# A change to a kernel

A Trainium2 kernel in raw Bass. Each change is traced through the code before it is run; then its result is given, and at the end why.

## The inputs

From the reference program:

~~~python
kernel_name = 'mk_adj_ffn_d2_adj_r2_3c74ca'
~~~

The reference program's inputs, by name, type and shape:

~~~text
x: float32 [128, 64, 128]
adj: int32 [128, 64, 64]
nodemask: float32 [128, 64]
L0_gnn_weight: float32 [3, 128, 128]
L0_gnn_w_ih: float32 [384, 128]
L0_gnn_w_hh: float32 [384, 128]
L0_gnn_b_ih: float32 [384]
L0_gnn_b_hh: float32 [384]
L0_ffn_Wg: float32 [8, 128]
L0_ffn_bg: float32 [8]
L0_ffn_W1: float32 [8, 512, 128]
L0_ffn_b1: float32 [8, 512]
L0_ffn_W2: float32 [8, 128, 512]
L0_ffn_b2: float32 [8, 128]
L1_gnn_W_fwd: float32 [128, 128]
L1_gnn_W_bwd: float32 [128, 128]
L1_gnn_W_loop: float32 [128, 128]
L1_gnn_Wg_fwd: float32 [128, 128]
L1_gnn_Wg_bwd: float32 [128, 128]
L1_gnn_Wg_loop: float32 [128, 128]
L1_gnn_b_fwd: float32 [39, 128]
L1_gnn_b_bwd: float32 [39, 128]
L1_gnn_b_loop: float32 [1, 128]
L1_gnn_bg_fwd: float32 [39, 128]
L1_gnn_bg_bwd: float32 [39, 128]
L1_gnn_bg_loop: float32 [1, 128]
L1_ffn_Wr: float32 [128, 8]
L1_ffn_br: float32 [8]
L1_ffn_ln_g: float32 [8, 128]
L1_ffn_ln_b: float32 [8, 128]
L1_ffn_W1: float32 [8, 128, 512]
L1_ffn_b1: float32 [8, 512]
L1_ffn_W2: float32 [8, 512, 128]
L1_ffn_b2: float32 [8, 128]
~~~

## The kernel

This version passes the check below. Parts that the changes do not touch are left out, as marked.

~~~python
import math
from contextlib import ExitStack
import concourse.bass as bass
from concourse import mybir
F32 = mybir.dt.float32
F16 = mybir.dt.float16
I32 = mybir.dt.int32
ALU = mybir.AluOpType
ACT = mybir.ActivationFunctionType
AX_X = mybir.AxisListType.X
P = 128
NODES = 64
E = 8
HID = 512
CH = HID // P
LAYERS = 3
QUAD = 4
GT = 4
GW = GT * P
BLK = 512
HALF = BLK // 2
RING = 3
ROW = 2 * P + 8
EARLY = 5 * RING
CARRY = 4
# ... lines 26 to 40 left out
def program(nc, ins, out):
    TOK = ins["x"].shape[0] * NODES
    NT = TOK // P
    NG = NT // GT
# ... lines 45 to 47 left out
    NBLK = FULL + HALVES // 2
# ... lines 49 to 51 left out
    with ExitStack() as ctx:
        def sb(name, shape, dt, c=ctx):
            return c.enter_context(nc.sbuf_tensor(name, shape, dt))
        CAP = TOK + BLK
        DUMP = E * CAP
        slots = [nc.dram_tensor(f"slots{m}", [DUMP + BLK, ROW // 2], I32).ap() for m in range(2)]
        kept = [nc.dram_tensor(f"kept{m}", [P, 2 * E * HID], F16).ap() for m in range(2)]
        second = nc.dram_tensor("second", [P, 2 * E * HID], F16).ap()
        results = [nc.dram_tensor(f"results{m}", [2 * TOK, P], F32).ap() for m in range(2)]
        X = sb("X", [P, NT, P], F32)
        ADJ = sb("ADJ", [P, NT, NODES], I32)
        MASK = sb("MASK", [P, NT, P], F16)
        W1 = sb("W1", [P, 2, E * HID], F16)
        W2 = sb("W2", [P, 2, E * CH * P], F16)
        EMPTY = W1[:, 0, 0:GT * ROW].rearrange("p (r c) -> p r c", r=GT)
        ROWS32 = sb("ROWS", [P, NT, ROW // 2], I32)
        ROWS = ROWS32[:, :, :].bitcast(F16)
        ident = sb("ident", [P, P], F16)
        identf = sb("identf", [P, P], F32)
        before = sb("before", [P, P], F16)
# ... lines 72 to 74 left out
        mhalf = sb("mhalf", [P, 3 * GT], F32)
        revidx = sb("revidx", [P, E], F32)
        WHH = sb("WHH", [P, 2, 3 * P], F16)
        WIH = sb("WIH", [P, LAYERS, 2, 3 * P], F16)
# ... lines 79 to 88 left out
        WGATE = sb("WGATE", [P, 2, 2, E], F16)
        VT = sb("VT", [P, 112], F32)
# ... lines 91 to 93 left out
        S = sb("S", [P, NT, E], F32)
        prob = sb("prob", [P, NT], F32)
        pos = sb("pos", [P, 2, NT], I32)
        owner = sb("owner", [P, FULL + HALVES], I32)
        general = sb("general", [P, 1], I32)
        CARRIED_1 = 2 * (NT - QUAD * GT)
        CARRIED_2 = sum(relational_sends(NG))
# ... lines 101 to 104 left out
        sent = [[ctx.enter_context(nc.semaphore(f"sent{m}_{part}")) for part in ("early", "late")] for m in range(2)]
# ... lines 106 to 108 left out
        phase(nc, (gated_graph, ins, k, sent[0][0]),
              (experts, k, "1", ACT.Relu, C_B1A, C_B2, 0, sent[0], CARRIED_1))
        phase(nc, (relational, ins, k, sent[1][0]),
              (experts, k, "2", ACT.Gelu, C_B1B, C_B2 + E, 1, sent[1], CARRIED_2))
        combine(nc, k)
def phase(nc, *parts):
    had = list(nc.free_semaphores)
    with ExitStack() as keep:
        over = keep.enter_context(nc.semaphore("over"))
        block = keep.enter_context(nc.Block(no_gpsimd_drain=True))
        for n, (run, *args) in enumerate(parts):
# ... lines 120 to 123 left out
    with nc.Block(no_gpsimd_drain=True) as block:
        @block.gpsimd
        def _(pool):
            first = used[0]
            for a, b in zip(used, used[1:] + [None]):
                if b != a + 1:
                    pool.sem_clear(range(first, a + 1))
                    first = b
# ... lines 132 to 150 left out
def tiles_of(buf, t, n):
    return buf[:, bass.ds(t, n), :]
# ... lines 153 to 156 left out
def part_norm(dve, k, x_of, st, mv, sems, n, var=None):
# ... lines 158 to 168 left out
    dve.tensor_scalar(mv[:, :, 1] if var is None else var, mv[:, :, 1], EPS, None, ALU.add).then_inc(var_done, 1)
def root(pool, k, mv, rstd, sems, n, var=None):
    pool.wait_ge(sems[2], n)
    pool.tensor_tensor(rstd[:, :], mv[:, :, 1] if var is None else var, k["mhalf"][:, 0:GT], ALU.pow).then_inc(sems[3], 1)
def finish_norm(dve, x_of, out_of, mv, rstd, sems, n):
    dve.wait_ge(sems[3], n)
    for q in range(GT):
        i = dve.tensor_scalar(out_of(q), x_of(q), mv[:, q, 0:1], rstd[:, q:q + 1], ALU.subtract, ALU.mult)
    i.then_inc(sems[4], 1)
def lo_part(dve, out, src, hi):
    return dve.scalar_tensor_tensor(out=out, in0=src, scalar=AS, in1=hi, op0=ALU.mult, op1=ALU.subtract)
def opening(nc, block, keep, over, ins, k):
    X, ADJ, MASK, ROWS, NG, NT, NBLK = (k[n] for n in ("X", "ADJ", "MASK", "ROWS", "NG", "NT", "NBLK"))
    banks, VT, ident, identf = k["banks"], k["VT"], k["ident"], k["identf"]
    W = (k["W1"], k["W2"])
    PARTS, WIDE, LOADS = 4, E * HID // 4, 4
    with ExitStack() as ctx:
        def sb(name, shape):
            return [ctx.enter_context(nc.sbuf_tensor(f"n_{name}{p}", shape, F32)) for p in range(2)]
        def one(name, shape, dt=F32):
            return ctx.enter_context(nc.sbuf_tensor("n_" + name, shape, dt))
        def sem(name):
            return keep.enter_context(nc.semaphore("n_" + name))
        norm, st, mv, rstd = sb("norm", [P, GT, P]), sb("st", [P, GT, 6]), sb("mv", [P, GT, 2]), sb("rstd", [P, GT])
        stage, SPL = sb("stage", [P, E * HID]), one("split", [P, 2, E * HID], F16)
        rbf, wr, gbf = one("rbf", [1, 2 * P]), one("wr", [P, E]), one("gbf", [P, 2, E])
        free = MASK[:, :, :].rearrange("p t d -> p (t d)").bitcast(F32)
        V = free[:, 0:P]
        SM = free[:, P:16 * P].rearrange("p (n d) -> p n d", d=P)
        ST = free[:, 16 * P:28 * P].rearrange("p (n d) -> p n d", d=P)
        prod = k["W2"][:, :, :].rearrange("p s n -> p (s n)").bitcast(F32)[:, 0:18 * P].rearrange("p (n d) -> p n d", n=6)
        EMPTY = k["EMPTY"]
        lns = [sem(n) for n in ("stats", "aggr", "var", "rstd", "norm")]
        x_in = [sem(f"x_in{n}") for n in range(LOADS)]
        hi, lo, loaded, adj_in, consts, consts_0, chain = (
            sem(n) for n in ("hi", "lo", "small_in", "adj_in", "consts", "consts_0", "chain"))
        small_ps, small_sb, small_done, mask_zero, empty_set, empty_out = (
            sem(n) for n in ("small_ps", "small_sb", "small_done", "mask_zero", "empty_set", "empty_out"))
# ... lines 207 to 211 left out
        def _(sp):
# ... lines 213 to 218 left out
            for n, w in enumerate(("loop", "fwd", "bwd")):
# ... lines 220 to 228 left out
            for m in range(2):
                small(V[k["C_B2"] + m * E:k["C_B2"] + (m + 1) * E, :], ins[f"L{m}_ffn_b2"])
            small(rbf[:, 0:P], ins["L1_gnn_b_loop"])
            small(rbf[:, P:2 * P], ins["L1_gnn_bg_loop"])
# ... lines 233 to 238 stand in the diff
                         ins["L0_ffn_W2"].rearrange("e d h -> d e h")).then_inc(w_in[1], 16)
            sp.wait_ge(empty_set, 1)
            for slots in k["slots"]:
                sp.dma_start(slots[k["DUMP"]:k["DUMP"] + BLK, :].rearrange("(p r) c -> p (r c)", p=P),
                             flat(EMPTY[:, :, :]).bitcast(I32)).then_inc(empty_out, 16)
# ... lines 244 to 249 stand in the diff
            pool.memset(k["before"][:, :], 0.0).then_inc(consts_0, 1)
            pool.memset(k["ones"][:, :], 1.0)
            pool.memset(k["mhalf"][:, :], -0.5)
            pool.memset(k["ones16"][:, :], AS).then_inc(consts, 1)
            pool.wait_ge(consts_0, 4)
            pool.memset(EMPTY[:, :, 2 * P:2 * P + 2].bitcast(F32), 4.0 * NT * P)
            pool.memset(EMPTY[:, :, 2 * P + 6:2 * P + 8].bitcast(F32), -1.0).then_inc(empty_set, 1)
            for m in (ident, identf):
                pool.affine_select(out=m[:, :], in_=m[:, :], compare_op=ALU.not_equal, fill=1.0, base=0,
# ... lines 259 to 266 left out
            pool.iota(k["marks"][:, :], pattern=[[BLK, NT * P // BLK]], base=0, channel_multiplier=0,
# ... lines 268 to 270 left out
            pool.iota(k["ROWS32"][:, :, P:P + 1].bitcast(F32), pattern=[[1, NT], [1, 1]], base=NT * P,
                      channel_multiplier=NT, allow_small_or_imprecise_dtypes=True)
            for g in range(NG):
                root(pool, k, mv[g % 2], rstd[g % 2], lns, g + 1)
# ... lines 275 to 280 stand in the diff
            pe.wait_ge(loaded, NSMALL)
            pe.transpose(banks[0][:, 0:k["NV"]], V[0:k["NV"], :], identf[0:k["NV"], 0:k["NV"]]).then_inc(small_ps, 1)
            for n, src in enumerate([0, 1, 2, 3, 4, 5, 6, 7, 8, 12, 13, 14]):
                pe.transpose(banks[1 + n // 4][:, n % 4 * P:(n % 4 + 1) * P], SM[:, src, :],
# ... lines 285 to 303 left out
        def _(act):
            def his(g, p):
                act.wait_ge(lns[4], g + 1)
                act.activation(tiles_of(ROWS, GT * g, GT)[:, :, 0:P], norm[p][:, :, :], ACT.Copy, scale=AS).then_inc(hi, 1)
# ... lines 308 to 335 left out
            for n in range(LOADS):
                t = slice(n * NT // LOADS, (n + 1) * NT // LOADS)
                act.dma_start(X[:, t, :], k["x_v"][:, t, :]).then_inc(x_in[n], 16)
            act.dma_start(ADJ[:, :, :], k["adj_v"]).then_inc(adj_in, 16)
# ... lines 340 to 353 left out
        def _(dve):
# ... lines 355 to 359 left out
            def split(hi, lo, src, scale):
                link(dve.tensor_scalar(hi, src, scale, None, ALU.mult))
                return dve.scalar_tensor_tensor(out=lo, in0=src, scalar=scale, in1=hi, op0=ALU.mult, op1=ALU.subtract)
            def stats(g, p):
                if g % (NG // LOADS) == 0:
                    dve.wait_ge(x_in[g // (NG // LOADS)], 16)
                part_norm(dve, k, lambda q: tile_of(X, GT * g + q), st[p], mv[p], lns, g + 1)
            def norms(g, p):
                wait_from(dve, hi, g - 1)
                finish_norm(dve, lambda q: tile_of(X, GT * g + q), lambda q: norm[p][:, q, :], mv[p], rstd[p], lns, g + 1)
            def los(g, p):
                dve.wait_ge(hi, g + 1)
                rows = tiles_of(ROWS, GT * g, GT)
                lo_part(dve, rows[:, :, P:2 * P], norm[p][:, :, :], rows[:, :, 0:P]).then_inc(lo, 1)
# ... lines 374 to 404 left out
            for s in range(NG + 2):
# ... lines 406 to 414 left out
                    small_biases()
                if s == 6:
                    small_products()
                if s == 7:
# ... lines 419 to 429 stand in the diff
            return ctx.enter_context(nc.sbuf_tensor(tag + "_" + name, shape, dt))
        def sem(name):
            return keep.enter_context(nc.semaphore(tag + "_" + name))
        wide = sb("wide", [P, 6 * T * E]) if room is None else room
        part = lambda a, n: wide[:, a * T * E:(a + n) * T * E]
        pair = lambda a: part(a, 2).rearrange("p (c t e) -> p c t e", c=2, e=E)
        single = lambda a: part(a, 1).rearrange("p (t e) -> p t e", e=E)
# ... lines 437 to 442 left out
        self.chain, self.picked, self.gapped, self.ranked, self.weighed, self.placed = (
            sem(n) for n in ("chain", "picked", "gapped", "ranked", "weighed", "placed"))
# ... lines 445 to 457 left out
def first_choice(dve, k, R, t0, T):
    link = linked(dve, R)
    S, revidx = tiles_of(k["S"], t0, T), by_expert(k["revidx"][:, :], T)
    tmp, hot, rest = R.tmp[:, 0, 0:T, :], R.hot[:, 0, 0:T, :], R.rest[:, 0:T, :]
    who = tag_of(k, t0, T, 3)
    link(dve.tensor_reduce(R.top[0][:, 0:T], S, AX_X, ALU.max))
    link(dve.tensor_tensor(tmp, S, by_tile(R.top[0][:, 0:T], T), ALU.is_equal))
    link(dve.tensor_tensor(tmp, tmp, revidx, ALU.mult))
    link(dve.tensor_reduce(who, tmp, AX_X, ALU.max))
    link(dve.tensor_tensor(hot, revidx, who.to_broadcast([P, T, E]), ALU.is_equal))
    link(dve.scalar_tensor_tensor(out=rest, in0=hot, scalar=-BIG, in1=S, op0=ALU.mult, op1=ALU.add))
    link(dve.tensor_reduce(R.top[1][:, 0:T], rest, AX_X, ALU.max))
    dve.tensor_tensor(R.gap[:, 0:T], R.top[0][:, 0:T], R.top[1][:, 0:T], ALU.subtract).then_inc(R.gapped, 1)
def second_choice(dve, k, R, T):
    link = linked(dve, R)
    revidx = by_expert(k["revidx"][:, :], T)
    tmp, hot, rest = R.tmp[:, 1, 0:T, :], R.hot[:, 1, 0:T, :], R.rest[:, 0:T, :]
    link(dve.tensor_tensor(tmp, rest, by_tile(R.top[1][:, 0:T], T), ALU.is_equal))
    link(dve.tensor_tensor(tmp, tmp, revidx, ALU.mult))
    link(dve.tensor_reduce(R.second[:, 0:T], tmp, AX_X, ALU.max))
    link(dve.tensor_tensor(hot, revidx, by_tile(R.second[:, 0:T], T), ALU.is_equal))
    dve.tensor_tensor(R.both[:, 0:T, :], R.hot[:, 0, 0:T, :], hot, ALU.add).then_inc(R.picked, 1)
def weigh(act, k, R, b, t0, T):
    act.wait_ge(R.gapped, b + 1)
    act.activation(k["prob"][:, t0:t0 + T], R.gap[:, 0:T], ACT.Sigmoid, scale=1 / PS)
    act.activation(tag_of(k, t0, T, 1), R.gap[:, 0:T].rearrange("p (t o) -> p t o", o=1), ACT.Sigmoid, scale=-1 / PS)\
        .then_inc(R.weighed, 1)
def ranks_of(bank, T):
    return bank[:, 0:(T + 1) * E].rearrange("p (t e) -> p t e", e=E)
def rank(pe, k, R, b, T, bank):
    pe.wait_ge(R.picked, b + 1)
    o = ranks_of(bank, T)
    pe.matmul(o[:, 0:T, :], k["before"][:, :], R.both[:, 0:T, :], start=True, stop=False, skip_group_check=True)
    for t in range(T):
        i = pe.matmul(o[:, t + 1:T + 1, :], k["ones"][:, :], R.both[:, t:t + 1, :].to_broadcast([P, T - t, E]),
                      start=False, stop=t == T - 1, skip_group_check=True)
    i.then_inc(R.ranked, 1)
def place(dve, k, R, b, t0, T, bank):
    link = linked(dve, R)
    o, base, slot, tmp = ranks_of(bank, T), k["base"], R.slot[:, 0:T, :], R.tmp[:, :, 0:T, :]
    dve.wait_ge(R.ranked, b + 1)
    link(dve.tensor_tensor(slot, o[:, 0:T, :], by_expert(base[:, :], T), ALU.add))
    link(dve.tensor_tensor(base[:, :], o[:, T, :], base[:, :], ALU.add))
    link(dve.tensor_tensor(tmp, R.hot[:, :, 0:T, :],
                           slot.rearrange("p (o t) e -> p o t e", o=1).to_broadcast([P, 2, T, E]), ALU.mult))
    dve.wait_ge(R.weighed, b + 1)
    dve.tensor_tensor(tag_of(k, t0, T, 2), k["prob"][:, t0:t0 + T].rearrange("p (t o) -> p t o", o=1),
                      tag_of(k, t0, T, 1), ALU.subtract)
    link(dve.tensor_reduce(R.row[:, :, 0:T], tmp, AX_X, ALU.add))
    dve.tensor_copy(k["pos"][:, :, t0:t0 + T], R.row[:, :, 0:T]).then_inc(R.placed, 1)
def send(pool, k, slots, sem, n):
    t, c = n // 2, n % 2
    pool.indirect_dma_start(
        out=slots, out_offset=bass.IndirectOffsetOnAxis(ap=k["pos"][:, c, t:t + 1], axis=0),
        in_=k["ROWS32"][:, t, :], in_offset=None).then_inc(sem, 16)
class Blocks:
    def __init__(self, nc, ctx, keep, k, tag, room=None):
        def sb(name, shape):
            return ctx.enter_context(nc.sbuf_tensor(tag + "_" + name, shape, F32))
        N, M = max(EARLY, k["HALVES"]), k["NT"] * P // BLK
# ... lines 518 to 524 left out
        self.chain = keep.enter_context(nc.semaphore(tag + "_blocks"))
        self.links = 0
def whole_blocks(dve, k, B, more, op):
    link = linked(dve, B)
    M = k["NT"] * P // BLK
# ... lines 530 to 548 left out
    each = BLK // size
# ... lines 550 to 584 left out
def late_table(dve, k, B, done):
    link = linked(dve, B)
    taken, M = k["taken"], k["NT"] * P // BLK
# ... lines 588 to 606 left out
def gated_graph(nc, block, keep, over, ins, k, sent):
    X, MASK, ROWS, WHH, WIH, ADJ, S = (k[n] for n in ("X", "MASK", "ROWS", "WHH", "WIH", "ADJ", "S"))
    W2, VT, WGATE, NT = (k[n] for n in ("W2", "VT", "WGATE", "NT"))
    ident, gru_b, banks = k["ident"], k["gru_b"], k["banks"]
    QUADS = k["NG"] // QUAD
    PER = LAYERS * QUAD
    T = QUAD * GT
    LAST = PER * QUADS
    SEND0, SENDS = 9, 3
    PIECES = 8
    with ExitStack() as ctx:
        def sb(name, shape, dt):
            return ctx.enter_context(nc.sbuf_tensor(name, shape, dt))
        def sem(name):
            return keep.enter_context(nc.semaphore("a_" + name))
        four, two = range(QUAD), range(2)
        H = [sb(f"a_H{p}", [P, GW], F32) for p in four]
        hT_room = [sb(f"a_hT{p}", [P, 2, GW], F16) for p in range(QUAD + 1)]
        R, Z, Y = ([sb(f"a_{n}{j}", [P, GW], F32) for j in two] for n in ("R", "Z", "Y"))
        TT = [sb(f"a_TT{j}", [P, GW], F32) for j in two]
        tok = [sb(f"a_tok{p}", [P, 2, GT, P], F16) for p in four]
        agg = [sb(f"a_agg{j}", [P, 2, GW], F16) for j in two]
        norm = [sb(f"a_norm{j}", [P, GT, P], F32) for j in two]
        xT = [sb(f"a_xT{j}", [P, 2, GW], F16) for j in two]
        st, mv = ([sb(f"a_{n}{j}", [P, GT, w], F32) for j in two] for n, w in (("st", 6), ("mv", 2)))
        rstd = [sb(f"a_rstd{j}", [P, GT], F32) for j in two]
# ... lines 633 to 640 left out
        turned = [sem(f"turned{j}") for j in two]
        h_turned = [sem(f"h_turned{j}") for j in four]
        late_ps, late_sb = sem("late_ps"), sem("late_sb")
        lns = [sem(n) for n in ("stats", "aggr", "var", "rstd", "norm")]
        s_hi, s_lo, s_ps, score = (sem(n) for n in ("s_hi", "s_lo", "s_ps", "score"))
# ... lines 646 to 648 left out
        piece_in, piece_out = [sem(f"piece_in{j}") for j in four], [sem(f"piece_out{j}") for j in two]
        b_ps, gain_set, piece_hi, piece_lo, b_new = (sem(n) for n in ("b_ps", "gain_set", "piece_hi", "piece_lo", "b_new"))
        gain = sb("a_gain", [P, E], F32)
        spare = W2[:, :, :].rearrange("p s n -> p (s n)").bitcast(F32)
        n_q = 6 * T * E
        Q = Route(nc, ctx, keep, k, "q", T, spare[:, 0:n_q])
        B = Blocks(nc, ctx, keep, k, "q", spare[:, n_q:])
        raw = [spare[:, (4 + j) * HID:(5 + j) * HID] for j in four]
        cut = [sb(f"a_cut{j}", [P, 2, HID], F16)[:, :, :] for j in two]
        N_PIECE = 2 * E
        AG, TR, EB, SC = banks[0:4]
# ... lines 660 to 672 left out
        def _(sp):
# ... lines 674 to 678 left out
            def keep(i):
                e = i % E
                sp.dma_start(k["kept"][i // E].rearrange("p (s n) -> p s n", s=2)[:, :, e * HID:(e + 1) * HID],
# ... lines 682 to 688 left out
            def turn_start(g):
                it, p = g // QUAD, g % QUAD
                wait_from(sp, end_ps, g - QUAD)
                for q in range(GT):
                    sp.dma_start_transpose(hT(it, p)[:, :, q * P:(q + 1) * P], tile_of(ROWS, GT * g + q)[:, 0:2 * P])\
                        .then_inc(h_turned[g % QUAD], 16)
            sp.dma_start(k["second"], W2[:, :, :].rearrange("p s n -> p (s n)")).then_inc(second_kept, 16)
# ... lines 696 to 701 stand in the diff
                if i + 4 < N_PIECE:
# ... lines 703 to 709 stand in the diff
                for p in four:
                    turn(QUAD * it + p)
                if it + 2 < QUADS:
                    turn_start(QUAD * (it + 2))
            for j in two:
                sp.wait_ge(piece_out[j], 16 * (N_PIECE // 2))
        @block.tensor
        def _(pe):
# ... lines 718 to 723 left out
            def aggregate(m, it, l, p):
# ... lines 725 to 727 left out
                for q in range(GT):
                    t = GT * (QUAD * it + p) + q
                    for s in range(2):
                        h = tok[p][:, s, q, :] if l else tile_of(ROWS, t)[:, s * P:(s + 1) * P]
                        i = pe.matmul(AG[:, q * P:(q + 1) * P], h, tile_of(MASK, t),
# ... lines 733 to 749 left out
            def end(it, p):
                pe.wait_ge(h_lo, PER * it + PER - QUAD + p + 1)
                wait_from(pe, x_new, QUAD * it + p)
                if p == 0:
                    wait_from(pe, score, QUAD * it)
# ... lines 755 to 768 left out
            def scores(g):
# ... lines 770 to 773 left out
                wait_from(pe, score, g - 1)
                if g % QUAD == 0:
                    if g:
                        pe.wait_ge(Q.placed, g // QUAD)
# ... lines 778 to 786 left out
            def router(it, s):
                if 4 <= s < 4 + QUAD:
                    scores(QUAD * it + s - 4)
                if s == SEND0:
                    rank(pe, k, Q, it, T, SC)
# ... lines 792 to 805 left out
            def step(m, it, l, p):
# ... lines 807 to 836 left out
                if m < LAST and it:
                    router(it - 1, m % PER)
# ... lines 839 to 847 left out
            late = lambda p: scores(QUAD * (QUADS - 1) + p)
            late_turn(0)
            for p in four[1:]:
                late_turn(p)
                late(p - 1)
            late(QUAD - 1)
            router(QUADS - 1, SEND0)
        @block.scalar
        def _(act):
# ... lines 857 to 862 left out
            def back(count, p):
# ... lines 864 to 888 left out
            def his(g):
                act.wait_ge(lns[4], g + 1)
                act.activation(tiles_of(ROWS, GT * g, GT)[:, :, 0:P], norm[g % 2][:, :, :], ACT.Copy, scale=AS)\
# ... lines 892 to 896 left out
            def router(it, s):
                if 2 <= s < 2 + QUAD:
                    his(QUAD * it + s - 2)
                if s == 8:
                    weigh(act, k, Q, it, T * it, T)
# ... lines 902 to 908 left out
            def step(m, it, l, p):
                if m >= 2:
                    new(m - 2)
                if l:
                    back(2 * QUAD * it + QUAD * (l - 1) + p + 1, p)
# ... lines 914 to 945 left out
        def _(dve):
# ... lines 947 to 996 left out
            def scores(g):
                dve.wait_ge(s_ps, g + 1)
                dve.tensor_tensor(tiles_of(S, GT * g, GT), SB[g % 2][:, 0:GT * E].rearrange("p (q e) -> p q e", e=E),
                                  k["gate_b"][:, 0:1, :].to_broadcast([P, GT, E]), ALU.add).then_inc(score, 1)
# ... lines 1001 to 1023 left out
            def router(it, s):
                g = QUAD * it + s
                if 2 <= s < 2 + QUAD:
                    los(g - 2)
                if 1 <= s < 1 + QUAD:
                    norms(g - 1)
                if s < QUAD:
                    stats(g)
                if 4 <= s < 4 + QUAD:
                    scores(g - 4)
                if s == 7:
                    if it == 0:
                        dve.wait_ge(second_kept, 16)
                    dve.wait_ge(score, QUAD * it + QUAD)
                    first_choice(dve, k, Q, T * it, T)
                if s == 8:
                    second_choice(dve, k, Q, T)
                if s == SEND0:
                    place(dve, k, Q, it, T * it, T, SC)
                if s == SEND0 + 1 and it == QUADS - 2:
                    dve.wait_ge(Q.placed, it + 1)
                    early_table(dve, k, B, tabled)
# ... lines 1046 to 1097 left out
            dve.wait_ge(score, QUAD * QUADS)
# ... lines 1099 to 1102 left out
        def _(pool):
            def norm_root(g):
                root(pool, k, mv[g % 2], rstd[g % 2], lns, g + 1)
            def pass_on(b, i):
                if i == 0:
                    pool.wait_ge(Q.placed, b + 1)
# ... lines 1109 to 1129 left out
def experts(nc, block, keep, over, k, tag, func, b1_col, b2_col, m, sent, first):
    W1, W2, VT, owner, banks, identf = (k[n] for n in ("W1", "W2", "VT", "owner", "banks", "identf"))
    NBLK, NT, start_row, end_row, owned = (k[n] for n in ("NBLK", "NT", "start_row", "end_row", "owned"))
    FULL = k["FULL"]
    slots = k["slots"][m]
    x_rows = slots.bitcast(F16)
    N_EARLY, N_ALL = 2 * (NT - QUAD * GT), 2 * NT
    with ExitStack() as ctx:
        def sb(name, shape, dt):
            return ctx.enter_context(nc.sbuf_tensor("e" + tag + name, shape, dt))
        def sem(name):
            return keep.enter_context(nc.semaphore("e" + tag + name))
        ring = range(RING)
        label = sb("label", [P, NBLK * GT, 4], I32)
        chosen, part = (sb(n, [P, 2 * RING, GT // 2], F32) for n in ("chosen", "part"))
# ... lines 1145 to 1174 left out
        def parts(b):
            if isinstance(b, int) and b >= FULL:
                return [(2 * b - FULL + h, slice(h * HALF, (h + 1) * HALF)) for h in range(2)]
            return [(b, slice(0, BLK))]
# ... lines 1179 to 1188 left out
        def _(sp):
            def load(b):
                found = []
                for h, (at, cols) in enumerate(parts(b)):
# ... lines 1193 to 1198 left out
            def read_tags(b, found):
                wait_from(sp, homes, b // RING)
                for row, (at, cols) in zip(found, parts(b)):
                    n = cols.stop - cols.start
                    q0 = GT * b + cols.start // P
                    sp.dma_start(label[:, q0:q0 + n // P, :],
                                 slots[bass.ds(row, n), P:P + 4].rearrange("(q p) c -> p q c", p=P))\
                        .then_inc(tagged[b % RING], 16)
            def tail(e):
                row = sp.value_load(end_row[0:1, e:e + 1], min_val=0, max_val=k["DUMP"])
                sp.dma_start(slots[bass.ds(row, BLK), :], slots[k["DUMP"]:k["DUMP"] + BLK, :]).then_inc(tails, 16)
            sp.wait_ge(sent[0], 16 * N_EARLY)
# ... lines 1211 to 1214 left out
            if m == 0:
                sp.dma_start(W2[:, :, :].rearrange("p s n -> p (s n)"), k["second"]).then_inc(second_in, 16)
            for b in range(NBLK):
# ... lines 1218 to 1221 left out
                if b + RING == EARLY:
                    sp.wait_ge(listed, 1)
                    sp.wait_ge(tails, 16 * E)
                    sp.wait_ge(sent[1], 16 * (N_ALL - N_EARLY))
# ... lines 1226 to 1231 left out
        def _(pool):
            def pass_on(n):
                send(pool, k, slots, sent[n >= N_EARLY], n)
            pool.wait_ge(over, 4)
            for n in range(first, N_ALL):
                pass_on(n)
            for b in range(NBLK):
                pool.wait_ge(y_sb, b + 1)
                for q in range(GT):
                    pool.indirect_dma_start(
                        out=k["results"][m],
                        out_offset=bass.IndirectOffsetOnAxis(ap=home[:, GT * b + q:GT * b + q + 1], axis=0),
                        in_=ys[b % RING][:, q * P:(q + 1) * P], in_offset=None, bounds_check=2 * NT * P - 1,
# ... lines 1245 to 1248 left out
        def _(pe):
            def who(b):
                return [owner_of(pe, at) for at, cols in parts(b)]
            def up_c(b, j, es, i, c):
# ... lines 1253 to 1255 left out
                for h, (e, (at, cols)) in enumerate(zip(es, parts(b))):
                    t = passes(pe, HB[c][:, cols], lambda s: W1[:, s, bass.ds(e * HID + c * P, P)],
                               lambda s: turned_rows(b, j, h)[:, s, :], h == 0, True)
                t.then_inc(h_ps, 1)
            def down_c(b, j, v, es, c):
# ... lines 1261 to 1263 left out
                for h, (e, (at, cols)) in enumerate(zip(es, parts(b))):
                    t = passes(pe, YT[v][:, cols], lambda s: W2[:, s, bass.ds(e * HID + c * P, P)],
# ... lines 1266 to 1299 left out
        def _(act):
            def step(b, j, i, v):
# ... lines 1302 to 1310 left out
                def hi(c):
# ... lines 1312 to 1314 left out
                for c in range(1, CH):
                    hidden(c)
                    hi(c - 1)
                hi(CH - 1)
            rounds(act, step)
        @block.vector
        def _(dve):
            def lo(b, j, c):
# ... lines 1323 to 1325 left out
            def addresses(b, i):
# ... lines 1327 to 1335 left out
                dve.tensor_tensor(part[:, :, :], chosen[:, :, :], word(2), ALU.mult).then_inc(weight, 1)
                dve.scalar_tensor_tensor(out=three(home), in0=chosen[:, :, :], scalar=-float(NT * P), in1=word(0),
                                         op0=ALU.mult, op1=ALU.add)
                dve.wait_ge(weight, i + 1)
                dve.tensor_tensor(three(share), part[:, :, :], word(1), ALU.add).then_inc(homes, 1)
# ... lines 1341 to 1356 left out
            for c in range(CH):
                lo(0, 0, c)
            late_table(dve, k, B, listed)
            def step(b, j, i, v):
# ... lines 1361 to 1366 left out
                for c in range(CH):
                    if not last(b):
                        lo(b + 1, (j + 1) % RING, c)
                if m == 0 and isinstance(b, int) and b == RING - 1:
                    for h in range(2):
                        half = slice(h * NODES, (h + 1) * NODES)
                        dve.tensor_scalar(k["MASK"][half, :, half], k["ADJ"][half, :, :], 1, None, ALU.is_equal)
# ... lines 1374 to 1378 left out
def mix(dve, k, G, t0, sem_half, sem_full, n):
    xg = flat(tiles_of(k["X"], t0, GT))
    for c, done in ((0, sem_half), (1, sem_full)):
        dve.tensor_tensor(xg, xg, flat(G[:, c, :, :]), ALU.add).then_inc(done, 1)
        dve.wait_ge(done, n)
def fetch(sp, k, m, g, G, sem):
# ... lines 1385 to 1402 stand in the diff
    with ExitStack() as ctx:
        def sb(name, shape, dt):
            return ctx.enter_context(nc.sbuf_tensor("c_" + name, shape, dt))
        def sem(name):
            return keep.enter_context(nc.semaphore("c_" + name))
        two = range(2)
        G = [sb(f"G{p}", [P, 2, GT, P], F32) for p in two]
        norm_a = [sb(f"norm_a{p}", [P, GT, P], F32) for p in two]
        tok_a = [sb(f"tok_a{p}", [P, 2, GT, P], F16) for p in two]
        xT_a = [sb(f"xT_a{p}", [P, 2, GW], F16) for p in two]
        sg = [sb(f"sg{p}", [P, GT, P], F32) for p in two]
        norm_c, rl = sb("norm_c", [P, GT, P], F32), sb("rl", [P, GT, P], F32)
        vs = sb("vs", [P, 2, GT, P], F16)
        xT_b = sb("xT_b", [P, 2, GW], F16)
        val = sg
        st, mv = ([[sb(f"{n}{a}{p}", [P, GT, w], F32) for p in two] for a in range(2)] for n, w in (("st", 6), ("mv", 2)))
        var = [sb(f"var{p}", [P, 3 * GT], F32) for p in two]
# ... lines 1420 to 1426 stand in the diff
        AC, AT = sb("AC", [P, GT, P], F16), sb("AT", [P, GT, P], F16)
        HG = sb("HG", [P, GT, 2, 2, P], F32)
        BB = sb("BB", [P, 2, 2, P], F32)
        SUM = sb("SUM", [P, 2, 2, P], F32)
# ... lines 1431 to 1436 left out
        gathered = [sem(f"fetched{p}") for p in two]
        half, full = sem("half"), sem("full")
        stats_a, aggr_a, var_a, stats_c, aggr_c, spread_c, var_c, rooted, shifted_a, shifted_c, norm_as, norm_cs = (
            sem(n) for n in ("stats_a", "aggr_a", "var_a", "stats_c", "aggr_c", "spread_c", "var_c", "rooted",
# ... lines 1441 to 1444 left out
        b_ps, b_sb, score_ps, score, unscaled, hi_c, lo_c, ready, tabled = (
            sem(n) for n in ("b_ps", "b_sb", "score_ps", "score", "unscaled", "hi_c", "lo_c", "ready", "tabled"))
        (rv_set, rows_packed, g_zero, g_clip, g_ps, g_at, g_hg_ps, g_hg, g_bias, g_sum, g_sig, g_val, g_hi, g_ops,
         g_used) = (sem("g_" + n) for n in ("rv", "packed", "zero", "clip", "ps", "at", "hgps", "hg", "bias", "sum",
                                            "sig", "val", "hi", "ops", "used"))
        V, RL, TA, TBk, SC, GB = banks[0:2], banks[2:4], banks[4], banks[5], banks[6], banks[7]
# ... lines 1451 to 1453 left out
        GBh = GB[:, 0:256].bitcast(F16)
        xs_of = lambda g: (lambda q: tile_of(X, GT * g + q))
        def if_general(eng):
            n = eng.value_load(k["general"][0:1, 0:1], min_val=0, max_val=NT * P * NODES)
            return eng.If(n > 0)
        SENDS = relational_sends(NG)
        def steps(eng, step):
            for s in range(len(SENDS)):
                step(s)
        @block.gpsimd
        def _(pool):
# ... lines 1465 to 1467 left out
            def roots(s):
                lo, hi = 0 if s < NG else GT, 3 * GT if 3 <= s < NG + 3 else GT
                if s < NG:
                    pool.wait_ge(var_a, s + 1)
# ... lines 1472 to 1507 stand in the diff
                for s in range(2):
                    for q in range(GT):
                        i = pe.transpose(dst[:, s, q * P:(q + 1) * P], src[:, s, q, :], ident[:, :])
                return i
# ... lines 1512 to 1528 left out
            def neighbours(g, p):
                pe.wait_ge(v_lo, g + 1)
                wait_from(pe, rel_sb, g - 1)
                for q in range(GT):
                    for s in range(2):
                        i = pe.matmul(RL[p][:, q * P:(q + 1) * P], tile_of(MASK, GT * g + q), vs[:, s, q, :],
                                      start=(q == 0 and s == 0), stop=True, skip_group_check=True)
                general(g, p)
                pe.matmul(GB[:, 0:E], ident[:, :], WGATE[:, 1, 0, :], start=True, stop=True)\
                    .then_inc(rel_ps, 1)
            def general(g, p):
                with if_general(pe):
# ... lines 1541 to 1545 left out
                    for q in range(GT):
                        wait_from(pe, g_hg, GT * g + q)
                        passes(pe, GB[:, :].rearrange("p (a b) -> p a b", a=2),
                               lambda s: xT_a[p][:, s, q * P:(q + 1) * P],
                               lambda s: WREL[:, 1:3, s, :], True, True).then_inc(g_hg_ps, 1)
                    def rel(r):
                        for q in range(GT):
                            pe.wait_ge(g_ops, (g * RELS + r) * GT + q + 1)
                            for d in two:
                                for s in two:
# ... lines 1556 to 1567 left out
            def scores(g):
                pe.wait_ge(b_sb, g + 1)
                wait_from(pe, score, g)
# ... lines 1571 to 1574 left out
            def step(s):
# ... lines 1576 to 1578 left out
                    turn_b(s - 4)
                if 0 <= s - 4 < NG:
                    scores(s - 4)
                if 0 <= s - 1 < NG:
# ... lines 1583 to 1591 stand in the diff
            def relu(g, p):
                act.wait_ge(rel_ps, g + 1)
                wait_from(act, x_rel, g)
                act.activation(flat(rl[:, :, :]), RL[p][:, :], ACT.Relu, scale=1 / WS).then_inc(rel_sb, 1)
            def sig(g, p):
                for v in two:
# ... lines 1598 to 1605 left out
            def norms_a(g, p):
                act.wait_ge(shifted_a, g + 1)
                normed(norm_a[p], g, rstd[g % 4], shift_a[p]).then_inc(norm_as, 1)
                act.wait_ge(norm_as, g + 1)
                act.activation(flat(tok_a[p][:, 0, :, :]), flat(norm_a[p][:, :, :]), ACT.Copy, scale=AS)\
                    .then_inc(hi_a, 1)
            def norms_c(g, p):
                act.wait_ge(shifted_c, g + 1)
                normed(norm_c, g, rstd[(g + 3) % 4][:, GT:2 * GT], shift_c[p]).then_inc(norm_cs, 1)
                act.wait_ge(norm_cs, g + 1)
                act.activation(tiles_of(ROWS, GT * g, GT)[:, :, 0:P], norm_c[:, :, :], ACT.Copy, scale=AS)\
# ... lines 1617 to 1631 left out
            def turned_b(g):
                act.wait_ge(b_ps, g + 1)
                wait_from(act, score_ps, g)
                act.activation(flat(xT_b[:, :, :]), flat(TBh), ACT.Copy).then_inc(b_sb, 1)
# ... lines 1636 to 1652 stand in the diff
                    general(s - 2, s % 2)
                    relu(s - 2, s % 2)
            steps(act, step)
        @block.vector
        def _(dve):
# ... lines 1658 to 1667 left out
                dve.wait_ge(aggr_done, g + 1)
            def mixture(g, p):
                dve.wait_ge(gathered[p], 16 * (g - p) + 32)
                mix(dve, k, G[p], GT * g, half, full, g + 1)
# ... lines 1672 to 1683 stand in the diff
                dve.wait_ge(spread_c, g + 1)
                dve.tensor_tensor(once, once, back_c[:, :], ALU.mult)
            def values(g, p):
                for v in two:
# ... lines 1688 to 1691 left out
            def sums(g, p):
                xg = flat(tiles_of(X, GT * g, GT))
# ... lines 1694 to 1698 left out
                dve.tensor_scalar(var[1 - p][:, GT:2 * GT], v, 1 + EPS, EPS * EPS, ALU.mult, ALU.add)
                dve.tensor_scalar(var[1 - p][:, 2 * GT:], v, EPS, None, ALU.add).then_inc(var_c, 1)
# ... lines 1701 to 1708 left out
            def general(g, p):
                with if_general(dve):
# ... lines 1711 to 1713 left out
                    for h in two:
                        part = slice(h * NODES, (h + 1) * NODES)
                        i = dve.tensor_scalar(AC[part, :, part], tiles_of(ADJ, GT * g, GT)[part, :, :], 0, RELS + 2,
# ... lines 1717 to 1720 left out
                    for q in range(GT):
                        dve.wait_ge(g_hg_ps, GT * g + q + 1)
                        dve.tensor_scalar(HG[:, q, :, :, :].rearrange("p a b c -> p (a b c)"), GB[:, :], 1 / PS, None,
# ... lines 1724 to 1745 left out
            def los_c(g):
                dve.wait_ge(hi_c, g + 1)
                rows = tiles_of(ROWS, GT * g, GT)
                lo_part(dve, rows[:, :, P:2 * P], norm_c[:, :, :], rows[:, :, 0:P]).then_inc(lo_c, 1)
            def scores(g):
                dve.wait_ge(score_ps, g + 1)
                sg4 = tiles_of(S, GT * g, GT)
                dve.tensor_tensor(sg4, SC[:, 0:GT * E].rearrange("p (q e) -> p q e", e=E),
                                  rstd[(g + 3) % 4][:, 2 * GT:].rearrange("p (q o) -> p q o", o=1).to_broadcast([P, GT, E]),
                                  ALU.mult).then_inc(unscaled, 1)
# ... lines 1756 to 1778 stand in the diff
                    sums(s - 3, (s - 3) % 2)
                if 0 <= s - 2 < NG:
# ... lines 1781 to 1793 stand in the diff
            steps(dve, step)
def combine(nc, k):
    NG, X = k["NG"], k["X"]
    RG = 4
    with ExitStack() as ctx:
        def sem(name):
            return ctx.enter_context(nc.semaphore("d_" + name))
        G = [ctx.enter_context(nc.sbuf_tensor(f"d_G{p}", [P, 2, GT, P], F32)) for p in range(RG)]
# ... lines 1802 to 1805 left out
        def _(sp):
            for g in range(NG):
                if g >= RG:
                    sp.wait_ge(full, g - RG + 1)
                fetch(sp, k, 1, g, G[g % RG], fetched[g % RG])
        @block.vector
        def _(dve):
            def four(it):
                for p in range(RG):
                    g = RG * it + p
                    dve.wait_ge(fetched[p], 32 * (it + 1))
                    mix(dve, k, G[p], GT * g, half, full, g + 1)
            turns(dve, NG // RG, four)
        @block.scalar
        def _(act):
            def group(g):
                act.wait_ge(full, g + 1)
                act.dma_start(k["out_v"][:, bass.ds(GT * g, GT), :], tiles_of(X, GT * g, GT)).then_inc(stored, 16)
# ... lines 1824 to 1844 left out
~~~

## The check

Each version is built for the chip and then run in the instruction-level simulator with its race detector on. The run must end, and the outputs must be finite and agree with the reference within bounds. A version can fail by a data race, a semaphore race, a deadlock, NaN or inf, wrong values, a read of memory that it has not written, or a refusal by the build. The simulator fills memory that was never written with NaN and refuses most reads of bytes that still belong to an earlier tile. The race detector takes semaphore waits and drains, with what follows from them, as order. Queue order serves between TensorE's matmuls and transposes, except in the row-tile case below; on another engine it does not order a compute instruction's write after an earlier compute instruction's read, whatever the distance. It also counts as data races, when nothing orders them, two engines on one PSUM bank and 32-partition quadrant, reads included; two matmuls from different row tiles of one tiling mode into one bank and quadrant; and two Pool instructions in which different Q7 cores both read or both write the same 16 partitions, the cores being counted from each operand's start partition. A wait on an engine's compute instruction covers its earlier compute instructions. Most reads of SBUF or PSUM bytes last written under another tensor's name are refused, padding included.

## Change 1, to the kernel above

~~~diff
--- before.py
+++ after.py
@@ -233,6 +233,7 @@
             small(wr[:, :], ins["L1_ffn_Wr"])
             small(gbf[:, 0, :], ins["L0_ffn_bg"].rearrange("(a e) -> a e", a=1).to_broadcast([P, E]))
             small(gbf[:, 1, :], ins["L1_ffn_br"].rearrange("(a e) -> a e", a=1).to_broadcast([P, E]))
+            sp.wait_ge(x_in[LOADS - 1], 16)
             sp.dma_start(stage[0][:, :].rearrange("p (n d) -> p n d", d=P),
                          ins["L0_ffn_W1"].rearrange("e (c p) d -> p (e c) d", p=P)).then_inc(w_in[0], 16)
             sp.dma_start(stage[1][:, :].rearrange("p (e h) -> p e h", e=E),
@@ -244,6 +245,13 @@
             sp.wait_ge(empty_out, 32)
         @block.gpsimd
         def _(pool):
+            def mask(n):
+                pool.wait_ge(adj_in, 16)
+                pool.wait_ge(mask_zero, n + 1)
+                for h in range(2):
+                    part = slice(h * NODES, (h + 1) * NODES)
+                    pool.tensor_scalar(tiles_of(MASK, NT // 4 * n, NT // 4)[part, :, part],
+                                       tiles_of(ADJ, NT // 4 * n, NT // 4)[part, :, :], 0, None, ALU.not_equal)
             pool.memset(EMPTY[:, :, :], 0.0).then_inc(consts_0, 1)
             pool.memset(ident[:, :], 0.0).then_inc(consts_0, 1)
             pool.memset(identf[:, :], 0.0).then_inc(consts_0, 1)
@@ -275,6 +283,8 @@
                 if 10 <= g < 14:
                     pool.wait_ge(small_done, 1)
                     pool.memset(tiles_of(MASK, NT // 4 * (g - 10), NT // 4), 0.0).then_inc(mask_zero, 1)
+                if g >= 12:
+                    mask(g - 12)
         @block.tensor
         def _(pe):
             pe.wait_ge(consts, 5)
@@ -419,11 +429,6 @@
                     small_relations()
                 if 0 <= s - 9 < 2 * PARTS:
                     fine(s - 9)
-            dve.wait_ge(adj_in, 16)
-            dve.wait_ge(mask_zero, 4)
-            for h in range(2):
-                part = slice(h * NODES, (h + 1) * NODES)
-                dve.tensor_scalar(MASK[part, :, part], ADJ[part, :, :], 0, None, ALU.not_equal)
 class Route:
     def __init__(self, nc, ctx, keep, k, tag, T, room=None):
         def sb(name, shape, dt=F32):
@@ -696,6 +701,7 @@
             sp.wait_ge(second_kept, 16)
             for i in four:
                 bring(i)
+            turn_start(QUAD)
             for i in range(N_PIECE):
                 sp.wait_ge(piece_lo, i + 1)
                 keep(i)
@@ -703,7 +709,6 @@
                     if i < E:
                         sp.wait_ge(b_ps, i + 1)
                     bring(i + 4)
-            turn_start(QUAD)
             for it in range(QUADS - 1):
                 for p in four[1:]:
                     turn_start(QUAD * (it + 1) + p)
@@ -1385,18 +1390,22 @@
     rows = k["results"][m].rearrange("(c p t) d -> p c t d", c=2, p=P)
     for c in range(2):
         sp.dma_start(G[:, c, :, :], rows[:, c, bass.ds(GT * g, GT), :]).then_inc(sem, 16)
-BATCH = 2
+BATCHES = [(0, 1), (1, 1)] + [(g, 2) for g in range(2, 16, 2)]
 ROUTED = 4
-EARLY_BATCH = 5
+SPLIT = 6
 def relational_sends(NG):
-    first = ROUTED + BATCH - 1 + 1
+    first = ROUTED + 1
     n = NG + ROUTED + 1
-    wanted = [0 if s < first else 4 * BATCH if s < NG else CARRY for s in range(n)]
+    wanted = [0 if s < first else (8, 6, 2)[s - first] if s < first + 3 else 8 if s < NG else CARRY for s in range(n)]
     early = 2 * GT * (NG - QUAD)
     return [max(min(w, early - sum(wanted[0:s])), 0) for s, w in enumerate(wanted)]
-def batch_at(s, late):
-    n = s - late - ROUTED - BATCH + 1
-    return (n // BATCH, late) if n >= 0 and n % BATCH == 0 and n // BATCH < 16 // BATCH else (None, None)
+def chosen_at(s):
+    for b, (g, n) in enumerate(BATCHES):
+        if g + n - 1 + ROUTED == s:
+            return b, g, n
+    return None, None, None
+def rooted_by(s):
+    return sum(1 if n < 3 or n >= SPLIT else 2 for n in range(s + 1))
 def relational(nc, block, keep, over, ins, k, sent):
     X, MASK, ADJ, ROWS, WREL, WGATE, S = (k[n] for n in ("X", "MASK", "ADJ", "ROWS", "WREL", "WGATE", "S"))
     ident, banks, NG, NT = k["ident"], k["banks"], k["NG"], k["NT"]
@@ -1420,7 +1429,7 @@
         rstd = [sb(f"rs{j}", [P, 3 * GT], F32) for j in range(4)]
         back_c = sb("back_c", [P, GT], F32)
         shift_a, shift_c = ([sb(f"shift_{n}{p}", [P, GT], F32) for p in two] for n in "ac")
-        T = BATCH * GT
+        T = 2 * GT
         Q = Route(nc, ctx, keep, k, "v", T)
         B = Blocks(nc, ctx, keep, k, "v")
         back = sem("weights_back")
@@ -1472,36 +1481,54 @@
                 if 3 <= s < NG + 3:
                     pool.wait_ge(var_c, s - 2)
                 if lo < hi:
-                    pool.tensor_tensor(rstd[s % 4][:, lo:hi], var[s % 2][:, lo:hi], k["mhalf"][:, lo:hi], ALU.pow)\
-                        .then_inc(rooted, 1)
+                    root_of(s, lo, hi)
+            def root_of(s, lo, hi):
+                pool.tensor_tensor(rstd[s % 4][:, lo:hi], var[s % 2][:, lo:hi], k["mhalf"][:, lo:hi], ALU.pow)\
+                    .then_inc(rooted, 1)
+            def sends(n, m):
+                for i in range(n, m):
+                    for b, (g, groups) in enumerate(BATCHES):
+                        if i == 2 * GT * g:
+                            pool.wait_ge(Q.placed, b + 1)
+                    send(pool, k, k["slots"][1], sent, i)
             def step(s):
-                roots(s)
-                n = sum(SENDS[0:s])
-                for i in range(n, n + SENDS[s]):
-                    if i % (2 * T) == 0:
-                        pool.wait_ge(Q.placed, i // (2 * T) + 1)
-                    send(pool, k, k["slots"][1], sent, i)
+                n, m = sum(SENDS[0:s]), sum(SENDS[0:s + 1])
+                if 3 <= s < SPLIT:
+                    pool.wait_ge(var_a, s + 1)
+                    root_of(s, 0, GT)
+                    ahead = min(n + 2, m)
+                    sends(n, ahead)
+                    pool.wait_ge(var_c, s - 2)
+                    root_of(s, GT, 3 * GT)
+                    sends(ahead, m)
+                else:
+                    roots(s)
+                    sends(n, m)
             steps(pool, step)
         @block.sync
         def _(sp):
-            for n, w in enumerate((k["W1"], k["W2"])):
-                sp.dma_start(w[:, :, :].rearrange("p s n -> p (s n)"), k["kept"][n]).then_inc(back, 16)
+            def weights(i):
+                n, part = i // 4, slice(i % 4 * E * HID // 2, (i % 4 + 1) * E * HID // 2)
+                w = (k["W1"], k["W2"])[n]
+                sp.dma_start(w[:, :, :].rearrange("p s n -> p (s n)")[:, part], k["kept"][n][:, part]).then_inc(back, 16)
+            for g in two:
+                fetch(sp, k, 0, g, G[g], gathered[g])
             for n, name in enumerate(("b_fwd", "bg_fwd", "b_bwd", "bg_bwd")):
                 sp.dma_start(relrows[:, n * P:(n + 1) * P], ins["L1_gnn_" + name]).then_inc(rows_packed, 16)
-            for g in two:
-                fetch(sp, k, 0, g, G[g], gathered[g])
             sp.wait_ge(rows_packed, 64)
             for g in range(NG):
                 if g + 2 < NG:
                     sp.wait_ge(full, g + 1)
                     fetch(sp, k, 0, g + 2, G[g % 2], gathered[g % 2])
+                if 2 <= g < 10:
+                    weights(g - 2)
                 with if_general(sp):
                     def rel(r):
                         wait_from(sp, g_used, (g * RELS + r) * GT)
                         sp.dma_start(BB[:, :, :, :].rearrange("p a b c -> p (a b c)"),
                                      relrows[bass.ds(r, 1), :].to_broadcast([P, 4 * P])).then_inc(g_bias, 16)
                     turns(sp, RELS, rel)
-            sp.wait_ge(back, 32)
+            sp.wait_ge(back, 128)
         @block.tensor
         def _(pe):
             def turn_over(dst, src):
@@ -1583,9 +1610,9 @@
                     values(s - 1, (s - 1) % 2)
                 if 0 <= s - 2 < NG:
                     neighbours(s - 2, s % 2)
-                b, late = batch_at(s, 0)
-                if late == 0:
-                    rank(pe, k, Q, b, T, GB)
+                b, g, n = chosen_at(s)
+                if n:
+                    rank(pe, k, Q, b, n * GT, GB)
             steps(pe, step)
         @block.scalar
         def _(act):
@@ -1636,17 +1663,19 @@
             def step(s):
                 if 0 <= s - 1 < NG:
                     turned_a(s - 1, (s - 1) % 2)
+                if s < SPLIT:
+                    norms_a(s, s % 2)
                 if 0 <= s - 4 < NG:
                     turned_b(s - 4)
                 if 0 <= s - 2 < NG:
                     v_his(s - 2, s % 2)
-                if s < NG:
+                if SPLIT <= s < NG:
                     norms_a(s, s % 2)
                 if 0 <= s - 3 < NG:
                     norms_c(s - 3, (s - 3) % 2)
-                b, late = batch_at(s, 0)
-                if late == 0:
-                    weigh(act, k, Q, b, T * b, T)
+                b, g, n = chosen_at(s)
+                if n:
+                    weigh(act, k, Q, b, GT * g, GT * n)
                 if 0 <= s - 1 < NG:
                     sig(s - 1, (s - 1) % 2)
                 if 0 <= s - 2 < NG:
@@ -1672,12 +1701,12 @@
                 moments(g, st[0][p], mv[0][p], stats_a, aggr_a)
                 dve.tensor_scalar(var[p][:, 0:GT], mv[0][p][:, :, 1], EPS, None, ALU.add).then_inc(var_a, 1)
             def shifts_a(g, p):
-                dve.wait_ge(rooted, g + 1)
+                dve.wait_ge(rooted, rooted_by(g - 1) + 1)
                 dve.scalar_tensor_tensor(out=shift_a[p][:, :], in0=mv[0][p][:, :, 0], scalar=-1.0,
                                          in1=rstd[g % 4][:, 0:GT], op0=ALU.mult, op1=ALU.mult).then_inc(shifted_a, 1)
             def shifts_c(g, p):
                 once, twice = rstd[(g + 3) % 4][:, 2 * GT:], rstd[(g + 3) % 4][:, GT:2 * GT]
-                dve.wait_ge(rooted, g + 4)
+                dve.wait_ge(rooted, rooted_by(g + 3))
                 dve.tensor_tensor(back_c[:, :], var[1 - p][:, GT:2 * GT], twice, ALU.mult).then_inc(spread_c, 1)
                 dve.scalar_tensor_tensor(out=shift_c[p][:, :], in0=mv[1][p][:, :, 0], scalar=-1.0,
                                          in1=twice, op0=ALU.mult, op1=ALU.mult).then_inc(shifted_c, 1)
@@ -1756,23 +1785,27 @@
                 dve.wait_ge(unscaled, g + 1)
                 dve.tensor_tensor(sg4, sg4, k["gate_b"][:, 1:2, :].to_broadcast([P, GT, E]), ALU.add)\
                     .then_inc(score, 1)
-            def router(s):
-                b, late = batch_at(s, 1)
-                if late == 1:
-                    place(dve, k, Q, b, T * b, T, GB)
-                    if b == EARLY_BATCH:
+            def put(s):
+                b, g, n = chosen_at(s - 1)
+                if n:
+                    place(dve, k, Q, b, GT * g, GT * n, GB)
+                    if g + n == NG - QUAD:
                         dve.wait_ge(Q.placed, b + 1)
                         early_table(dve, k, B, tabled)
-                b, late = batch_at(s, 0)
-                if late == 0:
-                    dve.wait_ge(score, BATCH * (b + 1))
-                    first_choice(dve, k, Q, T * b, T)
-                    second_choice(dve, k, Q, T)
+            def choose(s):
+                b, g, n = chosen_at(s)
+                if n:
+                    dve.wait_ge(score, g + n)
+                    first_choice(dve, k, Q, GT * g, GT * n)
+                    second_choice(dve, k, Q, GT * n)
             def step(s):
                 if s < NG:
                     mixture(s, s % 2)
                 if 0 <= s - 1 < NG:
                     los_a(s - 1, (s - 1) % 2)
+                put(s)
+                if s < SPLIT:
+                    shifts_a(s, s % 2)
                 if 0 <= s - 4 < NG:
                     los_c(s - 4)
                 if 0 <= s - 3 < NG:
@@ -1781,13 +1814,17 @@
                     values(s - 2, s % 2)
                 if 0 <= s - 4 < NG:
                     scores(s - 4)
-                router(s)
-                if s < NG:
+                if s >= SPLIT:
+                    choose(s)
+                if SPLIT <= s < NG:
                     shifts_a(s, s % 2)
                 if 0 <= s - 3 < NG:
                     shifts_c(s - 3, (s - 3) % 2)
                 if 0 <= s - 2 < NG:
                     v_los(s - 2, s % 2)
+                if s < SPLIT:
+                    choose(s)
+                if 0 <= s - 2 < NG:
                     general(s - 2, s % 2)
             dve.tensor_copy(k["base"][:, :], k["region"][:, :]).then_inc(ready, 1)
             dve.wait_ge(ready, 1)
~~~

### Trace

1. The hunks in the diff's order.
 - Opening, SP: a wait for `x_in[LOADS - 1]` >= 16 before the W1/W2 stage loads.
 - Opening, Pool: new `mask(n)` reads ADJ (I32) and writes MASK (F16) on partitions 0-63 and 64-127. It waits on `adj_in` and `mask_zero`, and is called at g = 12..15.
 - Opening, DVE: the old MASK compare and its two waits are removed.
 - Gated graph, SP: `turn_start(QUAD)` moves ahead of the piece loop (hT room, `h_turned[0]`).
 - `BATCHES`, `SPLIT`, `relational_sends`, `chosen_at`, `rooted_by` replace `BATCH`, `EARLY_BATCH`, `batch_at`.
 - Relational: `T = 2 * GT`; Pool splits its root at s = 3..5; SP brings the weights in eight parts; PE, ACT and DVE call the router through `chosen_at`; `shifts_a`, `norms_a`, `put` and `choose` move.

2. SP wait in the opening. ACT issues `act.dma_start(X[:, t, :], ...)` with `.then_inc(x_in[n], 16)`, and the total for n = 3 is exactly 16. Could ACT need SP's stage loads before it issues X? The printed loads follow only definitions and left-out lines 308 to 335, and no printed wait precedes them. Nothing printed makes a cycle.

3. Pool `mask`, counts. NG = 16 and NT = 64. The memsets at g = 10..13 bring `mask_zero` to 1..4. At g = 12 the count will reach 3 and `mask(0)` waits for 1. At g = 13 `mask(1)` waits for 2, then g = 14 for 3 and g = 15 for 4. No wait lacks its increment, and ADJ is complete after `adj_in` 16. Each compare is ordered after the memset of its own quarter. Operands are SBUF only, input and output starting on the same partition (0 or 64), so GPSIMD may take them.

4. Pool `mask`, cores. Are its neighbours ordered where different Q7 cores touch the same 16 partitions? By the check, cores count from each operand's start partition. The h = 1 compare starts at 64, so cores 0-3 serve 64-127. `root` writes `rstd[:, :]` and reads `mv` on all 128 partitions, so cores 4-7 serve 64-127 there.
 At g = 12 the order is root(12), memset of quarter 2, wait `mask_zero` >= 1, compare h = 0, compare h = 1. That wait covers only the first memset, of g = 10. The memset of quarter 2 writes partitions 64-79 with core 4, and the h = 1 compare writes 64-79 with core 0. No wait stands between them.
 After it comes root(13), whose only wait is `pool.wait_ge(sems[2], n)`, a DVE increment that does not depend on the compare. Core 4 can start root(13) while core 0 still reads and writes 64-79. The GPSIMD page of the Trainium skill states that consecutive Pool instructions are no barrier between the cores. At g = 14 root(14) and the h = 1 compare stand the same way: `mask_zero` >= 3 says nothing about root(14). The bytes differ, but the check names partitions and counts reads against reads too. This is a finding.

5. Who waits for the compares' result? The two `pool.tensor_scalar` calls carry no increment. The last pair, at g = 15, follows root(15), the last printed Pool instruction with an increment. Every earlier printed Pool write is covered by a later one (`consts`, `empty_set`, `rstd`, `mask_zero`). MASK is next read by PE in `aggregate` through `tile_of(MASK, t)`. The phase's block is `nc.Block(no_gpsimd_drain=True)`, whose name says that its exit does not drain Pool, while the old DVE compare did not depend on that. Lines 120 to 123 and 132 to 150 are left out and may hold another wait, so this stays a possible second race.

6. `turn_start(QUAD)` earlier. `wait_from(sp, end_ps, g - QUAD)` has count 0 for g = 4; with `wait_from(act, x_rel, g)` used as "g groups done", that means no wait. There are QUAD + 1 hT rooms, so group 4 plausibly takes the fifth, and its ROWS come from the opening. Could a group 0 wait on `h_turned[0]` be met by these increments? Printed SP calls start at group 4, so groups 0-3 use no such increment. The room mapping is in left-out lines; the count shows no cycle with the pieces.

7. Root counts. `rooted_by`: s = 0,1,2 give 1,2,3; s = 3,4,5 give 5,7,9; s = 6 gives 10. `shifts_a(3)` waits 4, the a-part of step 3; `shifts_c(0)` waits 5, the c-part. `shifts_a(6)` waits 10, the single root. Overwriting `rstd[0][:, 0:GT]` at s = 4 needs norms_a(0) finished. Pool waits `var_a` >= 5, and DVE's `los_a(0)` at step 1 came after ACT's `hi_a`. This closes.

8. Sends. SENDS at s = 5,6,7 are 8,6,2; s = 8..15 add 64, making 80; s = 16..19 add 16, making 96 = early; s = 20 is 0. `CARRIED_2` = 96 = `N_EARLY`. Batch starts are i = 0, 8, 16, 32, ..., 80. i = 0 at s = 5 waits `placed` 1, from put(5); i = 8 at s = 6 waits 2, from put(6); i = 16 at s = 8 waits 3, from put(8); i = 80 at s = 16 waits 7, from put(16). Each put stands before DVE's `sums`, and Pool has already given the a-root. There is no deadlock.

9. Router order. At step 4 DVE runs v_los(2) before choose(4). ACT has v_his(2) before `weigh`, so `gapped` arrives. PE's rank(4) writes GB and put(5) reads it. PE's next GB write, in neighbours(3), waits `v_lo` 4, which DVE gives after put(5). Could `first_choice` overwrite what place(5) reads? Place's links, and the `weighed` wait, precede choose(5). Groups g + n = 12 give b = 6 for `early_table`, at step 16. This closes.

10. Weights. Each part is 8 * 512 // 2 = 2048 columns; four parts make 8192 per tensor. Eight DMAs give 128, and `sp.wait_ge(back, 128)` takes only the full total. Fetch counts on `gathered` are unchanged.

11. Weighing. The relational rework holds in counts and order. The moved mask does not: the h = 1 compare at g = 12 has different cores from the memset before it and from root(13) after it on partitions 64-127, with no semaphore between, on every schedule. The unwaited result at the phase's end points to the same class. The forecast is a data race in the opening. What could save it is a detector that compares only overlapping bytes, together with a Pool drain in the left-out lines.

Verdict before the run: it fails with a data race (chance of passing: 27 in 100).

### Result

The version was refused by the build.

~~~text
AssertionError: tensor_scalar on nc.gpsimd: op0=not_equal and op1=bypass must each be one of bypass, add, subtract, mult, max, min, is_equal, is_gt, is_ge, is_le, is_lt, the Pool engine's TENSOR_SCALAR op set (neuron-cc: NCC_IXCG966 "Instruction engine check failed (Pool)"; a bit-vector op pair is a Vector-engine-only form there, NCC_IBIR766). not_equal and the bit-vector ops run on nc.vector.tensor_scalar; divide, pow, mod and abs_max on neither engine's tensor_scalar
  line 122, in phase: run(nc, block, keep, over, *args)
  line 246, in opening: @block.gpsimd
  line 287, in _: mask(g - 12)
  line 253, in mask: pool.tensor_scalar(tiles_of(MASK, NT // 4 * n, NT // 4)[part, :, part],
~~~

## Trying a fix

The message gives, on nc.gpsimd, op0=not_equal and op1=bypass. The allowed list has bypass but not not_equal, so op0 is the fault. The change moved the compare from dve.tensor_scalar, which takes it, to pool.tensor_scalar in mask(n), first called at g = 12. Step 3 missed this. A repair keeps the compare on Pool with an allowed pair: (ADJ == 0) == 0 is exactly ADJ != 0 for every integer, while is_gt would assume no negatives. No other printed Pool tensor_scalar exists. The refusal also hid steps 4 and 5: the h = 1 compare puts cores 0-3 on partitions 64-127, where root and memset use cores 4-7, and nothing waits for its result. Waits before and after each pair, inside mask, order both sides there.

~~~diff
--- before.py
+++ after.py
@@ -248,9 +248,12 @@
             def mask(n):
                 pool.wait_ge(adj_in, 16)
-                pool.wait_ge(mask_zero, n + 1)
+                pool.wait_ge(lns[3], n + 13)
+                pool.wait_ge(mask_zero, min(2 * n + 3, n + 4))
                 for h in range(2):
                     part = slice(h * NODES, (h + 1) * NODES)
-                    pool.tensor_scalar(tiles_of(MASK, NT // 4 * n, NT // 4)[part, :, part],
-                                       tiles_of(ADJ, NT // 4 * n, NT // 4)[part, :, :], 0, None, ALU.not_equal)
+                    i = pool.tensor_scalar(tiles_of(MASK, NT // 4 * n, NT // 4)[part, :, part],
+                                           tiles_of(ADJ, NT // 4 * n, NT // 4)[part, :, :], 0, 0, ALU.is_equal, ALU.is_equal)
+                i.then_inc(mask_zero, 1)
+                pool.wait_ge(mask_zero, min(2 * n + 4, n + 5))
             pool.memset(EMPTY[:, :, :], 0.0).then_inc(consts_0, 1)
             pool.memset(ident[:, :], 0.0).then_inc(consts_0, 1)
~~~

Both operations are allowed and give the same 0 or 1. Before the compares mask_zero reaches 3, 5, 6, 7, and after them 4, 6, 7, 8; lns[3] reaches 13 to 16 by the roots already issued. Each wait therefore counts increments already on their way, and root(13) cannot overlap an h = 1 compare. The risks are a left-out user of mask_zero and a fault in the relational rework, which this build never reached; passing is still more likely than not. Chance of passing: 68 in 100.

The patched version passed the check.

The run confirms that Pool accepts the pair and that the build and detector are satisfied; nothing was run on a chip. It does not show which added waits were needed, since none was tested alone. The patch cures the fault and keeps the change whole. It gives up overlap between Pool's compares, memsets and roots. "Nothing waits for its result" holds for printed lines only; lines 120 to 123 and 132 to 150 are left out.

## Why change 1 failed

The rule that decides the case is the builder's: `op0` and `op1` of a `tensor_scalar` issued on Pool must each be in the Pool engine's op set for that instruction, and `not_equal` is not in it. It comes from the message. Before the change, every printed `tensor_scalar`, both MASK compares included, stood on DVE, where `not_equal` is accepted. DVE's compares also stayed outside the Q7 core hazard.

On a chip. The build refuses this version, so no program exists and nothing reaches a chip.

The trace in hindsight. Step 3 went wrong. It concluded "GPSIMD may take them" from the memory space and the start partitions, and never tested the op against the engine. The printed kernel gave a hint, though not the rule. Pool's `not_equal` stood only as `compare_op` of `affine_select`, a different instruction. An elementwise op moved to another engine called for a check of its opcode set first.

Step 4's finding rests on sound core arithmetic: by start partition, partitions 64-79 go to core 0 in the h = 1 compare and to core 4 in the memset and `root`. The build refusal came before it, and no run tested it alone. Step 11 therefore forecast the wrong kind of failure: it named a data race, and the build refused the version before any detector ran. The patched version orders those pairs with waits. Step 5's possible race was not tested alone either; there the last `pool.wait_ge(mask_zero, ...)` holds Pool until the compare is complete.

The root, send and weight counts of steps 7, 8 and 10 agree with the printed code, and the patched version keeps those lines.

To carry over. When an elementwise instruction moves from VectorE to GPSIMD, check each ALU op against the set that GPSIMD accepts for that very instruction, before its waits and core mapping; `not_equal` in `affine_select` does not license it in `tensor_scalar`.
